# A change to a kernel

A Trainium2 kernel in Tile for eight cores. Each change is traced through the code before it is run; then its result is given, and at the end why.

## The inputs

From the reference program:

~~~python
kernel_name = 'mk_adj_preln_d2_adj_512_bb5bd6'
~~~

The reference program's inputs, by name, type and shape, before any split over the cores:

~~~text
x: bfloat16 [64, 256, 512]
adj: bfloat16 [64, 256, 256]
L0_gnn_Wq_w: bfloat16 [512, 512]
L0_gnn_Wq_b: bfloat16 [512]
L0_gnn_Wk_w: bfloat16 [512, 512]
L0_gnn_Wk_b: bfloat16 [512]
L0_gnn_Wv_w: bfloat16 [512, 512]
L0_gnn_Wv_b: bfloat16 [512]
L1_gnn_W: bfloat16 [512, 512]
L1_gnn_b: bfloat16 [512]
~~~

## The kernel

This version passes the check below.

~~~python
from concourse import bass, mybir
from concourse.libnrt import (
    PhysicalAddress,
    get_dma_mask_from_physical,
    logical_to_physical_core_id,
)
BF = mybir.dt.bfloat16
F32 = mybir.dt.float32
ACT = mybir.ActivationFunctionType
ALU = mybir.AluOpType
P = 128
NB = 8
N = 256
D = 512
R = 8
EPS = 1e-5
RD = D ** -0.5
SPLIT = [(NB - 2, 0), (NB - 1, 0), (NB - 1, 3)]
EW = D // R
MS = 5 * EW
def input_shard_spec():
    ax = ("core_a", "core_b", "hbm")
    return {"x": (ax, None, None), "adj": (ax, None, None), "L0_gnn_Wk_w": (None, ax)}
def _phys_of_rank(arm, r):
    base = arm.logical - arm.logical % 8
    return logical_to_physical_core_id(base + r, arm.node_id_4, trn_type="TRN2")
def kernel(tc, ins, outs):
    nc = tc.nc
    x, adj = ins["x"], ins["adj"]
    out = outs[0]
    outr = out.rearrange("(r g) (p t) d -> g p r t d", r=R, t=2)
    with (
        tc.tile_pool(name="const", bufs=1) as const,
        tc.tile_pool(name="io", bufs=4) as io,
        tc.tile_pool(name="wk", bufs=2) as wk,
        tc.tile_pool(name="small", bufs=4) as small,
        tc.tile_pool(name="ps", bufs=1, space=bass.MemoryType.PSUM) as ps,
    ):
        E_ = mybir.EngineType
        order = tc.manual_schedule(engines={E_.PE, E_.Activation, E_.DVE, E_.Pool, E_.SP})
        with order:
            _body(nc, tc, ins, x, adj, outr, const, io, wk, small, ps)
def _body(nc, tc, ins, x, adj, outr, const, io, wk, small, ps):
    nc.scalar.preload_act_table_set("natural_log_exp_and_others")
    zeros = const.tile([P, D], BF, name="zeros")
    nc.vector.memset(zeros[:], 0.0)
    ident = const.tile([P, P], BF, name="ident")
    nc.vector.memset(ident[:], 1.0)
    bq = const.tile([P, 4], BF, name="bq")
    nc.gpsimd.dma_start(out=bq[:], in_=ins["L0_gnn_Wq_b"].rearrange("(p t) -> p t", t=4))
    nc.gpsimd.affine_select(
        out=ident[:], in_=ident[:], pattern=[[-1, P]], compare_op=ALU.is_equal,
        fill=0.0, base=0, channel_multiplier=1,
    )
    ones = const.tile([P, 1], BF, name="ones")
    nc.vector.memset(ones[:], 1.0)
    epst = const.tile([P, 1], F32, name="epst")
    nc.vector.memset(epst[:], EPS)
    ident2 = const.tile([P, 2, N], BF, name="ident2")
    nc.gpsimd.memset(ident2[:], 0.0)
    for t in range(2):
        nc.gpsimd.tensor_copy(ident2[:, t, t * P:(t + 1) * P], ident[:])
    w1 = const.tile([P, 4, D], BF, name="w1")
    bv = const.tile([P, D], BF, name="bv")
    b1 = const.tile([P, D], BF, name="b1")
    M = const.tile([P, D, 5], BF, name="M")
    u = const.tile([P, 4], F32, name="u")
    wvT = const.tile([P, 4, D], BF, name="wvT")
    xs, adjs = [], []
    def load_x(g):
        xt = io.tile([P, 2, D], BF, name="xt")
        src = x[g].rearrange("(p t) d -> p t d", t=2)
        if g == 0:
            for t in range(2):
                nc.sync.dma_start(out=xt[:, t, :], in_=src[:, t, :])
        else:
            nc.sync.dma_start(out=xt[:], in_=src)
        xs.append(xt)
    def load_adj(g, at=None):
        at = io.tile([P, 2, N], BF, name="at") if at is None else at
        nc.sync.dma_start(out=at[:], in_=adj[g].rearrange("(p t) d -> p t d", t=2))
        adjs.append(at)
    def psum(name="big"):
        return ps.tile([P, 512], F32, name=name, tag="big", bufs=5)
    def tiny(name):
        return ps.tile([P, 8], F32, name=name, tag="tiny", bufs=1)
    def trp(name):
        return ps.tile([P, 8, P], BF, name=name, tag="tr", bufs=2)
    def flat(t):
        return t.rearrange("p a b -> p (a b)")
    def inv_sqrt(dst, src, bias):
        nc.scalar.activation(dst, src, ACT.Ln, bias=bias)
        nc.scalar.activation(dst, dst, ACT.Exp, scale=-0.5)
    S = [dict() for _ in range(NB)]
    def bn(src, between=lambda: None):
        st = small.tile([P, 2, 6], F32, name="st")
        mv = small.tile([P, 2, 2], F32, name="mv")
        nc.vector.bn_stats(st[:, 0, :], src[:, 0, :])
        between()
        nc.vector.bn_stats(st[:, 1, :], src[:, 1, :])
        for t in range(2):
            nc.vector.bn_aggr(mv[:, t, :], st[:, t, :])
        return mv
    def rstd(mv):
        rs = small.tile([P, 2], F32, name="rs")
        inv_sqrt(rs[:], mv[:, :, 1], epst[:])
        return rs
    def ln1_stats(g):
        s = S[g]
        s["mv1"] = bn(xs[g])
    def ln1_apply(g):
        s = S[g]
        if "rs1" not in s:
            s["rs1"] = rstd(s["mv1"])
        xn = s["xn"] = wk.tile([P, 2, D], BF, name="xn")
        for t in range(2):
            nc.vector.tensor_scalar(out=xn[:, t, :], in0=xs[g][:, t, :], scalar1=s["mv1"][:, t, 0:1], scalar2=s["rs1"][:, t:t + 1], op0=ALU.subtract, op1=ALU.mult)
    def make_xb(g):
        s = S[g]
        xb = s["xb"] = wk.tile([P, 2, D], BF, name="xb")
        for t in range(2):
            nc.gpsimd.tensor_tensor(out=xb[:, t, :], in0=xs[g][:, t, :], in1=bv[:], op=ALU.add)
    def degrees(g):
        s = S[g]
        deg = small.tile([P, 2], F32, name="deg")
        junk = wk.tile([P, 2, N], BF, name="junk", bufs=1)
        for t in range(2):
            nc.scalar.activation(junk[:, t, :], adjs[g][:, t, :], ACT.Copy, accum_out=deg[:, t:t + 1])
        dis = s["dis"] = small.tile([P, 2], F32, name="dis")
        inv_sqrt(dis[:], deg[:], 1.0)
        disb = s["disb"] = small.tile([P, 2], BF, name="disb")
        nc.scalar.activation(disb[:], dis[:], ACT.Copy)
    def trans_h(g):
        s = S[g]
        hT = s["hT"] = wk.tile([P, 4, N], BF, name="hT")
        pt = trp("pt")
        for t in range(2):
            for dt in range(4):
                nc.tensor.transpose(pt[:, dt * 2 + t, :], s["xn"][:, t, dt * P:(dt + 1) * P], ident[:])
        return hT, pt
    def relu_act(hT, pt):
        nc.scalar.activation(flat(hT[:]), flat(pt[:]), ACT.Relu)
    def relu_dve(hT, pt):
        nc.vector.tensor_scalar(out=flat(hT[:]), in0=flat(pt[:]), scalar1=0.0, scalar2=None, op0=ALU.max)
    def trans_adj(g):
        s = S[g]
        pa = trp("pa")
        for kt in range(2):
            for qt in range(2):
                nc.tensor.transpose(pa[:, kt * 2 + qt, :], adjs[g][:, qt, bass.ds(kt, P, step=2)], ident[:])
        adjT = s["adjT"] = wk.tile([P, 2, N], BF, name="adjT", bufs=3)
        nc.vector.tensor_copy(flat(adjT[:]), flat(pa[:, 0:4, :]))
        ahT = s["ahT"] = wk.tile([P, 2, N], BF, name="ahT", bufs=3)
        nc.gpsimd.tensor_tensor(out=ahT[:], in0=adjT[:], in1=ident2[:], op=ALU.add)
    def bias1(g):
        s = S[g]
        pr = tiny("pr")
        for qt in range(2):
            for kt in range(2):
                nc.tensor.matmul(pr[:, qt:qt + 1], s["adjT"][:, kt, qt * P:(qt + 1) * P], s["disb"][:, kt:kt + 1], start=kt == 0, stop=kt == 1)
        rb = s["rb"] = small.tile([P, 2], F32, name="rb")
        nc.vector.tensor_tensor(out=rb[:], in0=pr[:, 0:2], in1=s["dis"][:], op=ALU.add)
        nc.vector.tensor_tensor(out=rb[:], in0=rb[:], in1=s["dis"][:], op=ALU.mult)
    def proj_q(g, halves=(0, 1)):
        s = S[g]
        if 0 in halves:
            s["qT"] = wk.tile([P, 4, N], BF, name="qT")
        qT = s["qT"]
        for e2 in halves:
            pq = psum()
            for e1 in range(2):
                e = e2 * 2 + e1
                for dt in range(4):
                    nc.tensor.matmul(pq[:, e1 * N:(e1 + 1) * N], M[:, e * P:(e + 1) * P, dt], s["hT"][:, dt, :], start=dt == 0, stop=dt == 3)
            for e1 in range(2):
                e = e2 * 2 + e1
                nc.scalar.activation(qT[:, e, :], pq[:, e1 * N:(e1 + 1) * N], ACT.Identity, bias=u[:, e:e + 1])
    def proj_v(g, kt):
        s = S[g]
        if kt == 0:
            s["V"] = wk.tile([P, 2, D], BF, name="V")
        pv = psum()
        for dt in range(4):
            nc.tensor.matmul(pv[:], s["hT"][:, dt, kt * P:(kt + 1) * P], wvT[:, dt, :], start=dt == 0, stop=dt == 3)
        if "vsum" in s:
            nc.scalar.activation(s["V"][:, kt, :], pv[:], ACT.Copy, accum_out=s["vsum"][:, kt:kt + 1])
        else:
            nc.scalar.activation(s["V"][:, kt, :], pv[:], ACT.Copy)
    def scores(g):
        s = S[g]
        pS = psum()
        for kt in range(2):
            for e in range(4):
                nc.tensor.matmul(pS[:, kt * N:(kt + 1) * N], s["hT"][:, e, kt * P:(kt + 1) * P], s["qT"][:, e, :], start=e == 0, stop=e == 3)
        E = wk.tile([P, 2, N], BF, name="E", bufs=1)
        nc.scalar.activation(flat(E[:]), pS[:], ACT.Exp)
        pT = s["pT"] = wk.tile([P, 2, N], BF, name="pT")
        nc.vector.tensor_tensor(out=pT[:], in0=E[:], in1=s["adjT"][:], op=ALU.mult)
    def attend(g):
        s = S[g]
        V, pT = s["V"], s["pT"]
        ty = tiny("ty")
        for qt in range(2):
            for kt in range(2):
                nc.tensor.matmul(ty[:, qt:qt + 1], pT[:, kt, qt * P:(qt + 1) * P], ones[:], start=kt == 0, stop=kt == 1)
        rsum = small.tile([P, 2], F32, name="rsum")
        nc.vector.reciprocal(rsum[:], ty[:, 0:2])
        x1 = s["x1"] = wk.tile([P, 2, D], BF, name="x1")
        for qt in range(2):
            po = psum()
            for kt in range(2):
                nc.tensor.matmul(po[:], pT[:, kt, qt * P:(qt + 1) * P], V[:, kt, :], start=kt == 0, stop=kt == 1)
            nc.vector.scalar_tensor_tensor(out=x1[:, qt, :], in0=po[:], scalar=rsum[:, qt:qt + 1], in1=s["xb"][:, qt, :], op0=ALU.mult, op1=ALU.add)
    def last_means(g):
        s = S[g]
        vm = s["vm"] = small.tile([P, 2, 2], BF, name="vm", bufs=1)
        for i, c in ((0, -1.0 / D), (1, -RD / D)):
            nc.gpsimd.tensor_scalar(out=vm[:, :, i], in0=s["vsum"][:], scalar1=c, scalar2=None, op0=ALU.mult)
    def attend_last(g, first_half, second_half):
        s = S[g]
        V, pT = s["V"], s["pT"]
        ty = tiny("ty")
        for qt in range(2):
            for kt in range(2):
                nc.tensor.matmul(ty[:, qt:qt + 1], pT[:, kt, qt * P:(qt + 1) * P], ones[:], start=kt == 0, stop=kt == 1)
        rsum = small.tile([P, 2], F32, name="rsum")
        nc.vector.reciprocal(rsum[:], ty[:, 0:2])
        first_half(0)
        x1 = s["x1"] = wk.tile([P, 2, D], BF, name="x1")
        nm = small.tile([P, 2], F32, name="nm", bufs=1)
        for t in range(2):
            po = psum()
            for kt in range(2):
                nc.tensor.matmul(po[:], pT[:, kt, t * P:(t + 1) * P], V[:, kt, :], start=kt == 0, stop=kt == 1)
            nc.vector.scalar_tensor_tensor(out=x1[:, t, :], in0=po[:], scalar=rsum[:, t:t + 1], in1=s["xb"][:, t, :], op0=ALU.mult, op1=ALU.add)
            if t == 0:
                first_half(1)
                for kt in range(2):
                    nc.tensor.matmul(ty[:, 4:6], pT[:, kt, 0:P], s["vm"][:, kt, :], start=kt == 0, stop=kt == 1)
                nc.vector.scalar_tensor_tensor(out=nm[:], in0=ty[:, 4:6], scalar=rsum[:, 0:1], in1=s["nm0"][:], op0=ALU.mult, op1=ALU.add)
        h2 = s["h2"] = wk.tile([P, 2, D], BF, name="h2")
        ahS = s["ahS"] = wk.tile([P, 2, N], BF, name="ahS")
        st = small.tile([P, 2, 6], F32, name="st")
        mv = small.tile([P, 2, 2], F32, name="mv")
        rs = small.tile([P, 2], F32, name="rs")
        junk = wk.tile([P, 2, N], BF, name="junk", bufs=1)
        quarters = [next(second_half), next(second_half)]
        next(second_half)
        second_half.send(quarters[0])
        nc.scalar.activation(flat(junk[:]), x1[:, 0, :], ACT.Square, scale=RD, bias=nm[:, 1:2], accum_out=mv[:, 0, 1:2])
        second_half.send(quarters[1])
        nc.vector.bn_stats(st[:, 1, :], x1[:, 1, :])
        nc.vector.bn_aggr(mv[:, 1, :], st[:, 1, :])
        inv_sqrt(rs[:], mv[:, :, 1], epst[:])
        nc.vector.tensor_scalar(out=h2[:, 0, :], in0=x1[:, 0, :], scalar1=nm[:, 0:1], scalar2=0.0, op0=ALU.add, op1=ALU.max)
        nc.vector.tensor_scalar(out=h2[:, 1, :], in0=x1[:, 1, :], scalar1=mv[:, 1, 0:1], scalar2=0.0, op0=ALU.subtract, op1=ALU.max)
        for t in range(2):
            nc.vector.tensor_scalar(out=ahS[:, t, :], in0=s["ahT"][:, t, :], scalar1=rs[:, t:t + 1], scalar2=s["dis"][:, t:t + 1], op0=ALU.mult, op1=ALU.mult)
    def ln2_center(g, between=lambda: None):
        s = S[g]
        x1 = s["x1"]
        mv = s["mv2"] = bn(x1)
        between()
        h2 = s["h2"] = wk.tile([P, 2, D], BF, name="h2")
        for t in range(2):
            nc.vector.tensor_scalar(out=h2[:, t, :], in0=x1[:, t, :], scalar1=mv[:, t, 0:1], scalar2=0.0, op0=ALU.subtract, op1=ALU.max)
    def ln2_scale(g):
        s = S[g]
        rs = rstd(s["mv2"])
        ahS = s["ahS"] = wk.tile([P, 2, N], BF, name="ahS")
        for t in range(2):
            nc.vector.tensor_scalar(out=ahS[:, t, :], in0=s["ahT"][:, t, :], scalar1=rs[:, t:t + 1], scalar2=s["dis"][:, t:t + 1], op0=ALU.mult, op1=ALU.mult)
    def make_x1b(g):
        s = S[g]
        x1b = s["x1b"] = wk.tile([P, 2, D], BF, name="x1b")
        for t in range(2):
            tb = wk.tile([P, D], BF, name="tb", bufs=1)
            nc.gpsimd.tensor_scalar(out=tb[:], in0=b1[:], scalar1=s["rb"][:, t:t + 1], scalar2=0.0, op0=ALU.mult, op1=ALU.add)
            nc.gpsimd.tensor_tensor(out=x1b[:, t, :], in0=tb[:], in1=s["x1"][:, t, :], op=ALU.add)
    def scaled_b1(g):
        tb = wk.tile([P, 2, D], BF, name="xn")
        for t in range(2):
            nc.gpsimd.tensor_scalar(out=tb[:, t, :], in0=b1[:], scalar1=S[g]["rb"][:, t:t + 1], scalar2=0.0, op0=ALU.mult, op1=ALU.add)
        return tb
    def aggregate_rows(g):
        s = S[g]
        tT = s["tT"] = wk.tile([P, 4, N], BF, name="tT")
        for it in range(2):
            pf = [psum(), psum()]
            for jt in range(2):
                for f in range(4):
                    nc.tensor.matmul(pf[f // 2][:, f % 2 * P:(f % 2 + 1) * P], s["h2"][:, jt, f * P:(f + 1) * P], s["ahS"][:, jt, it * P:(it + 1) * P], start=jt == 0 and f % 2 == 0, stop=jt == 1 and f % 2 == 1)
            for i in range(2):
                nc.scalar.activation(tT[:, 2 * i:2 * i + 2, it * P:(it + 1) * P], pf[i][:, 0:N].rearrange("p (a b) -> p a b", a=2), ACT.Copy)
    def finish_out_pool(g, it, pw, c0, c1, halves):
        s = S[g]
        half = halves[:, it * 2 + c0 // 256, :]
        nc.scalar.activation(half, pw[:, c0:c1], ACT.Copy, scale=s["dis"][:, it:it + 1])
        nc.gpsimd.tensor_tensor(out=s["ot"][:, it, c0:c1], in0=half, in1=s["x1b"][:, it, c0:c1], op=ALU.add)
    def aggregate(g):
        s = S[g]
        tT = s["tT"] = wk.tile([P, 4, N], BF, name="tT")
        for f2 in range(2):
            pf = psum()
            for f1 in range(2):
                f = f2 * 2 + f1
                for jt in range(2):
                    nc.tensor.matmul(pf[:, f1 * N:(f1 + 1) * N], s["h2"][:, jt, f * P:(f + 1) * P], s["ahS"][:, jt, :], start=jt == 0, stop=jt == 1)
            nc.scalar.activation(flat(tT[:, f2 * 2:f2 * 2 + 2, :]), pf[:], ACT.Copy)
    def mix(g, it, c0, c1):
        s = S[g]
        pw = psum()
        for f in range(4):
            nc.tensor.matmul(pw[:, c0:c1], s["tT"][:, f, it * P:(it + 1) * P], w1[:, f, c0:c1], start=f == 0, stop=f == 3)
        return pw
    def finish_out(g, it, pw, c0, c1):
        s = S[g]
        if it == 0 and c0 == 0:
            s["ot"] = wk.tile([P, 2, D], BF, name="ot", bufs=3)
        nc.vector.scalar_tensor_tensor(out=s["ot"][:, it, c0:c1], in0=pw[:, c0:c1], scalar=s["dis"][:, it:it + 1], in1=s["x1b"][:, it, c0:c1], op0=ALU.mult, op1=ALU.add)
    wq = const.tile([P, 4, D], BF, name="wq")
    wks = const.tile([P, 4, EW], BF, name="wks")
    wv = const.tile([P, 4, D], BF, name="wv")
    bqr = const.tile([P, 4, P], BF, name="bqr")
    mine = const.tile([P, EW, 5], BF, name="mine")
    load_x(0)
    nc.sync.dma_start(out=wq[:], in_=ins["L0_gnn_Wq_w"].rearrange("(p t) d -> p t d", t=4))
    nc.sync.dma_start(out=wks[:], in_=ins["L0_gnn_Wk_w"].rearrange("(p t) d -> p t d", t=4))
    for t in (0, 2):
        nc.sync.dma_start(out=wv[:, t:t + 2, :], in_=ins["L0_gnn_Wv_w"].rearrange("(t p) d -> p t d", p=P)[:, t:t + 2, :])
    load_x(1)
    with tc.tile_pool(name="land", bufs=1) as land:
        recv = [land.tile([P, R - 1, 2, D], BF, name=f"recv{g}") for g in range(NB)]
        chunks = {g: [(0, 2, 0, D)] for g in range(NB)}
        chunks[NB - 3] = [(0, 1, 0, D), (1, 2, 0, D)]
        chunks[NB - 2] = [(t, t + 1, c, c + 256) for t in range(2) for c in (0, 256)]
        chunks[NB - 1] = [(t, t + 1, c, c + 256) for t in range(2) for c in (0, 256)]
        sem_of = {}
        nsem = 1
        for g in range(NB):
            for k in range(len(chunks[g])):
                halves_of = [(0, 64), (64, P)] if NB - 4 <= g <= NB - 3 or (g, k) in SPLIT else [(0, P)]
                sem_of[g, k] = [(p0, p1, nsem + i) for i, (p0, p1) in enumerate(halves_of)]
                nsem += len(halves_of)
        done_of = {NB - 2: nsem, NB - 1: nsem}
        nsem += 1
        def send(cc, g, ks):
            ot = S[g]["ot"]
            last = g == NB - 1
            for arm in tc.SwitchCoreId([mybir.EngineType.Pool, mybir.EngineType.SP], n=256):
                r = arm.logical % 8
                root = _phys_of_rank(arm, 0)
                if r == 0:
                    inc = 0
                    for q in range(1, 8):
                        inc += bin(get_dma_mask_from_physical(_phys_of_rank(arm, q), root)).count("1")
                    def collect(b, k):
                        lo, hi, c0, c1 = chunks[b][k]
                        for p0, p1, sem in sem_of[b, k]:
                            cc.wait_inc(cc.sems[sem], inc, acquire=[recv[b][p0:p1, :, lo:hi, c0:c1]])
                            nc.sync.dma_start(out=outr[b][p0:p1, 1:, lo:hi, c0:c1], in_=recv[b][p0:p1, :, lo:hi, c0:c1])
                    def store(b, ks):
                        lo, c0 = (min(chunks[b][k][i] for k in ks) for i in (0, 2))
                        hi, c1 = (max(chunks[b][k][i] for k in ks) for i in (1, 3))
                        nc.sync.dma_start(out=outr[b][:, 0, lo:hi, c0:c1], in_=S[b]["ot"][:, lo:hi, c0:c1])
                    plan = {
                        (NB - 2, 2): [],
                        (NB - 2, 3): [(store, (2, 3)), (collect, 2), (collect, 3)],
                        (NB - 1, 0): [(store, (0, 1)), (collect, 0), (store, (2, 3)), (collect, 1), (collect, 2), (collect, 3)],
                    }
                    for act, k in plan.get((g, ks[0]), [(store, ks)] + [(collect, k) for k in ks]):
                        act(g, k)
                else:
                    to = PhysicalAddress.from_phys(root, node_id=arm.node_id_4)
                    mask = get_dma_mask_from_physical(arm.pa.phys, root)
                    for k in ks:
                        lo, hi, c0, c1 = chunks[g][k]
                        for p0, p1, sem in sem_of[g, k]:
                            cc.remote_dma(
                                recv[g][p0:p1, r - 1, lo:hi, c0:c1], ot[p0:p1, lo:hi, c0:c1], remote_sem=cc.sems[sem], pid=to.pnc, routing_id=to.rid,
                                dma_engine_mask=mask, local_sem=cc.sems[done_of[g]] if g in done_of else None,
                            )
                    if last:
                        pieces = sum(len(sems) for (b, _), sems in sem_of.items() if b in done_of)
                        cc.wait_inc(
                            cc.sems[done_of[g]], pieces * bin(mask).count("1"),
                            acquire_for_writing=[S[b]["ot"][:] for b in done_of], block_collective=True,
                        )
        with tc.collective(
            replica_groups=[list(range(8))], shared_outs=[M[:]] + [t[:] for t in recv], sems=nsem
        ) as cc:
            warm = psum("warm")
            for _ in range(8):
                nc.tensor.matmul(warm[:], zeros[:, 0:P], zeros[:], start=True, stop=True)
            ln1_stats(0)
            nc.gpsimd.tensor_copy(bqr[:], bq[:].unsqueeze(2).to_broadcast([P, 4, P]))
            pm = psum()
            for dt in range(4):
                for o in range(4):
                    nc.tensor.matmul(pm[:, dt * EW:(dt + 1) * EW], wq[:, o, dt * P:(dt + 1) * P], wks[:, o, :], start=o == 0, stop=o == 3)
            for o in range(4):
                nc.tensor.matmul(pm[:, 4 * EW:MS], bqr[:, o, :], wks[:, o, :], start=o == 0, stop=o == 3)
            s0 = S[0]
            s0["rs1"] = rstd(s0["mv1"])
            nc.scalar.activation(mine[:].rearrange("p e j -> p j e"), pm[:, 0:MS].rearrange("p (j e) -> p j e", j=5), ACT.Copy)
            cc.remote_dma_broadcast_einops(
                M[:].rearrange("p (r e) j -> p r (e j)", r=R), flat(mine[:]), remote_sem=cc.sems[0], repeat="R p f -> S p R f",
            )
            at0 = io.tile([P, 2, N], BF, name="at")
            nc.gpsimd.memset(at0[:, 0, 0:2], 0.0)
            load_adj(0, at0)
            load_x(2)
            load_adj(1)
            nc.sync.dma_start(out=bv[:], in_=ins["L0_gnn_Wv_b"][:].partition_broadcast(P))
            load_adj(2)
            nc.sync.dma_start(out=w1[:], in_=ins["L1_gnn_W"].rearrange("(t p) d -> p t d", p=P))
            nc.sync.dma_start(out=b1[:], in_=ins["L1_gnn_b"][:].partition_broadcast(P))
            cc.wait_inc(cc.sems[0], 16, acquire=[M[:]])
            ln1_apply(0)
            relu_dve(*trans_h(0))
            for o2 in (0, 2):
                for d2 in (0, 2):
                    pt = ps.tile([P, 8, P], BF, name="ptb", tag="big", bufs=5)
                    for o in range(2):
                        for dt in range(2):
                            nc.tensor.transpose(pt[:, dt * 2 + o, :], wv[:, o2 + o, (d2 + dt) * P:(d2 + dt + 1) * P], ident[:])
                    to, frm = wvT[:, d2:d2 + 2, o2 * P:(o2 + 2) * P], pt[:, 0:4, :].rearrange("p (a b) c -> p a (b c)", a=2)
                    if o2 == 0:
                        nc.scalar.activation(to, frm, ACT.Copy)
                    else:
                        nc.vector.tensor_copy(to, frm)
            proj_v(0, 0)
            ln1_stats(1)
            ud = psum("ud")[:].rearrange("p (a b) -> p a b", a=4)
            nc.vector.tensor_tensor(
                out=ud, in0=M[:, :, 4].rearrange("p (a b) -> p a b", a=4),
                in1=ident[:].unsqueeze(1).to_broadcast([P, 4, P]), op=ALU.mult,
            )
            nc.vector.tensor_reduce(out=u[:], in_=ud, op=ALU.add, axis=mybir.AxisListType.X)
            ln1_apply(1)
            proj_v(0, 1)
            proj_q(0)
            h1 = trans_h(1)
            relu_dve(*h1)
            make_xb(0)
            trans_adj(0)
            degrees(0)
            S[2]["mv1"] = bn(xs[2], lambda: scores(0))
            trans_adj(1)
            proj_v(1, 0)
            proj_q(1, (0,))
            attend(0)
            ln2_center(0, lambda: ln1_apply(2))
            make_xb(1)
            make_xb(2)
            for g in range(NB):
                a, b = g + 1, g + 2
                if g + 3 < NB:
                    load_x(g + 3)
                    load_adj(g + 3)
                if g == 0:
                    proj_q(a, (1,))
                    ln2_scale(g)
                    proj_v(a, 1)
                    bias1(g)
                    hb = trans_h(b)
                    relu_act(*hb)
                    make_x1b(g)
                    scores(a)
                    aggregate(g)
                    trans_adj(b)
                    degrees(a)
                    attend(a)
                    ln2_center(a)
                    degrees(b)
                    for t in range(2):
                        finish_out(g, t, mix(g, t, 0, D), 0, D)
                    bias1(a)
                elif g < NB - 1:
                    make_x1b(g)
                    send(cc, g - 1, [len(chunks[g - 1]) - 1])
                    proj_q(a, (0,))
                    ln2_scale(g)
                    proj_q(a, (1,))
                    if b < NB:
                        ln1_stats(b)
                    if a == NB - 1:
                        S[a]["vsum"] = small.tile([P, 2], F32, name="vsum", bufs=1)
                    proj_v(a, 0)
                    bias1(a)
                    if b < NB:
                        scores(a)
                        ln1_apply(b)
                        make_xb(b)
                        aggregate(g)
                        proj_v(a, 1)
                        hb = trans_h(b)
                        trans_adj(b)
                        relu_act(*hb)
                    else:
                        tb7 = scaled_b1(a)
                        nmb = small.tile([P, 1], F32, name="nmb", bufs=1)
                        junk = wk.tile([P, 2, N], BF, name="junk", bufs=1)
                        nc.scalar.activation(flat(junk[:]), bv[:], ACT.Copy, scale=-1.0 / D, accum_out=nmb[:])
                        nm0 = S[a]["nm0"] = small.tile([P, 2], F32, name="nm0", bufs=1)
                        nc.vector.tensor_scalar(out=nm0[:, 0:1], in0=nmb[:], scalar1=S[a]["mv1"][:, 0, 0:1], scalar2=None, op0=ALU.subtract)
                        nc.vector.tensor_scalar(out=nm0[:, 1:2], in0=nm0[:, 0:1], scalar1=RD, scalar2=None, op0=ALU.mult)
                        scores(a)
                        aggregate(g)
                        proj_v(a, 1)
                        last_means(a)
                else:
                    for _ in range(2):
                        nc.tensor.matmul(warm[:], zeros[:, 0:P], zeros[:], start=True, stop=True)
                    aggregate_rows(g)
                    S[g]["x1b"] = wk.tile([P, 2, D], BF, name="x1b")
                    for t in range(2):
                        nc.vector.tensor_tensor(out=S[g]["x1b"][:, t, :], in0=tb7[:, t, :], in1=S[g]["x1"][:, t, :], op=ALU.add)
                if 0 < g < NB - 2:
                    finish_out(g, 0, mix(g, 0, 0, D), 0, D)
                    if len(chunks[g]) == 2:
                        send(cc, g, [0])
                    attend(a)
                    ln2_center(a)
                    degrees(b)
                    finish_out(g, 1, mix(g, 1, 0, D), 0, D)
                elif g == NB - 2:
                    halves = wk.tile([P, 4, N], BF, name="qT")
                    def first_half(k):
                        finish_out(g, 0, mix(g, 0, k * 256, k * 256 + 256), k * 256, k * 256 + 256)
                        if k == 1:
                            send(cc, g, [0, 1])
                    def second_half():
                        for k in range(2):
                            c = k * 256
                            yield mix(g, 1, c, c + 256)
                        for k in range(2):
                            c = k * 256
                            finish_out_pool(g, 1, (yield), c, c + 256, halves)
                            send(cc, g, [2 + k])
                        yield
                    attend_last(a, first_half, second_half())
                elif g:
                    for k, (lo, hi, c0, c1) in enumerate(chunks[g]):
                        pw = mix(g, lo, c0, c1)
                        finish_out(g, lo, pw, c0, c1)
                    send(cc, g, range(len(chunks[g])))
~~~

## The check

Each version is built for the chip and then run in the instruction-level simulator with its race detector on. The run must end, and the outputs must be finite and agree with the reference within bounds. A version can fail by a data race, a semaphore race, a deadlock, NaN or inf, wrong values, a read of memory that it has not written, or a refusal by the build. The simulator fills memory that was never written with NaN and refuses most reads of bytes that still belong to an earlier tile. Tile gives a tile its slot at its first write; tiles of one tag take their slots in the order in which the code first writes them, while other ready work may be reordered; a deadlock over slots is found when the kernel is built.

## Change 1, to the kernel above

~~~diff
--- before.py
+++ after.py
@@ -225,7 +225,7 @@
                 nc.tensor.matmul(ty[:, qt:qt + 1], pT[:, kt, qt * P:(qt + 1) * P], ones[:], start=kt == 0, stop=kt == 1)
         rsum = small.tile([P, 2], F32, name="rsum")
         nc.vector.reciprocal(rsum[:], ty[:, 0:2])
-        first_half(0)
+        first_half()
         x1 = s["x1"] = wk.tile([P, 2, D], BF, name="x1")
         nm = small.tile([P, 2], F32, name="nm", bufs=1)
         for t in range(2):
@@ -234,7 +234,6 @@
                 nc.tensor.matmul(po[:], pT[:, kt, t * P:(t + 1) * P], V[:, kt, :], start=kt == 0, stop=kt == 1)
             nc.vector.scalar_tensor_tensor(out=x1[:, t, :], in0=po[:], scalar=rsum[:, t:t + 1], in1=s["xb"][:, t, :], op0=ALU.mult, op1=ALU.add)
             if t == 0:
-                first_half(1)
                 for kt in range(2):
                     nc.tensor.matmul(ty[:, 4:6], pT[:, kt, 0:P], s["vm"][:, kt, :], start=kt == 0, stop=kt == 1)
                 nc.vector.scalar_tensor_tensor(out=nm[:], in0=ty[:, 4:6], scalar=rsum[:, 0:1], in1=s["nm0"][:], op0=ALU.mult, op1=ALU.add)
@@ -244,11 +243,8 @@
         mv = small.tile([P, 2, 2], F32, name="mv")
         rs = small.tile([P, 2], F32, name="rs")
         junk = wk.tile([P, 2, N], BF, name="junk", bufs=1)
-        quarters = [next(second_half), next(second_half)]
-        next(second_half)
-        second_half.send(quarters[0])
         nc.scalar.activation(flat(junk[:]), x1[:, 0, :], ACT.Square, scale=RD, bias=nm[:, 1:2], accum_out=mv[:, 0, 1:2])
-        second_half.send(quarters[1])
+        second_half()
         nc.vector.bn_stats(st[:, 1, :], x1[:, 1, :])
         nc.vector.bn_aggr(mv[:, 1, :], st[:, 1, :])
         inv_sqrt(rs[:], mv[:, :, 1], epst[:])
@@ -292,11 +288,15 @@
                     nc.tensor.matmul(pf[f // 2][:, f % 2 * P:(f % 2 + 1) * P], s["h2"][:, jt, f * P:(f + 1) * P], s["ahS"][:, jt, it * P:(it + 1) * P], start=jt == 0 and f % 2 == 0, stop=jt == 1 and f % 2 == 1)
             for i in range(2):
                 nc.scalar.activation(tT[:, 2 * i:2 * i + 2, it * P:(it + 1) * P], pf[i][:, 0:N].rearrange("p (a b) -> p a b", a=2), ACT.Copy)
-    def finish_out_pool(g, it, pw, c0, c1, halves):
-        s = S[g]
-        half = halves[:, it * 2 + c0 // 256, :]
-        nc.scalar.activation(half, pw[:, c0:c1], ACT.Copy, scale=s["dis"][:, it:it + 1])
-        nc.gpsimd.tensor_tensor(out=s["ot"][:, it, c0:c1], in0=half, in1=s["x1b"][:, it, c0:c1], op=ALU.add)
+    def over_degree(g, it):
+        s = S[g]
+        inv = small.tile([P, 1], F32, name="inv", bufs=1)
+        nc.vector.reciprocal(inv[:], s["dis"][:, it:it + 1])
+        y = s["y"] = wk.tile([P, D], BF, name="y", bufs=1)
+        nc.gpsimd.tensor_scalar(out=y[:], in0=s["x1b"][:, it, :], scalar1=inv[:], scalar2=0.0, op0=ALU.mult, op1=ALU.add)
+    def finish_out_act(g, it, pw, c0, c1):
+        s = S[g]
+        nc.scalar.activation(s["ot"][:, it, c0:c1], pw[:, c0:c1], ACT.Copy, scale=s["dis"][:, it:it + 1])
     def aggregate(g):
         s = S[g]
         tT = s["tT"] = wk.tile([P, 4, N], BF, name="tT")
@@ -307,11 +307,13 @@
                 for jt in range(2):
                     nc.tensor.matmul(pf[:, f1 * N:(f1 + 1) * N], s["h2"][:, jt, f * P:(f + 1) * P], s["ahS"][:, jt, :], start=jt == 0, stop=jt == 1)
             nc.scalar.activation(flat(tT[:, f2 * 2:f2 * 2 + 2, :]), pf[:], ACT.Copy)
-    def mix(g, it, c0, c1):
+    def mix(g, it, c0, c1, below=None):
         s = S[g]
         pw = psum()
+        if below is not None:
+            nc.tensor.matmul(pw[:, c0:c1], ident[:], below[:, c0:c1], start=True, stop=False)
         for f in range(4):
-            nc.tensor.matmul(pw[:, c0:c1], s["tT"][:, f, it * P:(it + 1) * P], w1[:, f, c0:c1], start=f == 0, stop=f == 3)
+            nc.tensor.matmul(pw[:, c0:c1], s["tT"][:, f, it * P:(it + 1) * P], w1[:, f, c0:c1], start=f == 0 and below is None, stop=f == 3)
         return pw
     def finish_out(g, it, pw, c0, c1):
         s = S[g]
@@ -344,9 +346,9 @@
                 nsem += len(halves_of)
         done_of = {NB - 2: nsem, NB - 1: nsem}
         nsem += 1
-        def send(cc, g, ks):
-            ot = S[g]["ot"]
-            last = g == NB - 1
+        def send(cc, *gs, ks=None):
+            last = NB - 1 in gs
+            pieces = [(g, k) for g in gs for k in ks or range(len(chunks[g]))]
             for arm in tc.SwitchCoreId([mybir.EngineType.Pool, mybir.EngineType.SP], n=256):
                 r = arm.logical % 8
                 root = _phys_of_rank(arm, 0)
@@ -363,27 +365,29 @@
                         lo, c0 = (min(chunks[b][k][i] for k in ks) for i in (0, 2))
                         hi, c1 = (max(chunks[b][k][i] for k in ks) for i in (1, 3))
                         nc.sync.dma_start(out=outr[b][:, 0, lo:hi, c0:c1], in_=S[b]["ot"][:, lo:hi, c0:c1])
-                    plan = {
-                        (NB - 2, 2): [],
-                        (NB - 2, 3): [(store, (2, 3)), (collect, 2), (collect, 3)],
-                        (NB - 1, 0): [(store, (0, 1)), (collect, 0), (store, (2, 3)), (collect, 1), (collect, 2), (collect, 3)],
-                    }
-                    for act, k in plan.get((g, ks[0]), [(store, ks)] + [(collect, k) for k in ks]):
+                    if last:
+                        plan = [(store, NB - 2, (0, 1))] + [(collect, NB - 2, k) for k in (0, 1)] + [(store, NB - 2, (2, 3))]
+                        plan += [(collect, NB - 2, k) for k in (2, 3)] + [(store, NB - 1, (0, 1)), (collect, NB - 1, 0), (store, NB - 1, (2, 3))]
+                        plan += [(collect, NB - 1, k) for k in (1, 2, 3)]
+                    else:
+                        (g,) = gs
+                        plan = [(store, g, ks)] + [(collect, g, k) for k in ks]
+                    for act, g, k in plan:
                         act(g, k)
                 else:
                     to = PhysicalAddress.from_phys(root, node_id=arm.node_id_4)
                     mask = get_dma_mask_from_physical(arm.pa.phys, root)
-                    for k in ks:
+                    for g, k in pieces:
                         lo, hi, c0, c1 = chunks[g][k]
                         for p0, p1, sem in sem_of[g, k]:
                             cc.remote_dma(
-                                recv[g][p0:p1, r - 1, lo:hi, c0:c1], ot[p0:p1, lo:hi, c0:c1], remote_sem=cc.sems[sem], pid=to.pnc, routing_id=to.rid,
+                                recv[g][p0:p1, r - 1, lo:hi, c0:c1], S[g]["ot"][p0:p1, lo:hi, c0:c1], remote_sem=cc.sems[sem], pid=to.pnc, routing_id=to.rid,
                                 dma_engine_mask=mask, local_sem=cc.sems[done_of[g]] if g in done_of else None,
                             )
                     if last:
-                        pieces = sum(len(sems) for (b, _), sems in sem_of.items() if b in done_of)
+                        sent = sum(len(sems) for (b, _), sems in sem_of.items() if b in done_of)
                         cc.wait_inc(
-                            cc.sems[done_of[g]], pieces * bin(mask).count("1"),
+                            cc.sems[done_of[NB - 1]], sent * bin(mask).count("1"),
                             acquire_for_writing=[S[b]["ot"][:] for b in done_of], block_collective=True,
                         )
         with tc.collective(
@@ -478,7 +482,7 @@
                     bias1(a)
                 elif g < NB - 1:
                     make_x1b(g)
-                    send(cc, g - 1, [len(chunks[g - 1]) - 1])
+                    send(cc, g - 1, ks=[len(chunks[g - 1]) - 1])
                     proj_q(a, (0,))
                     ln2_scale(g)
                     proj_q(a, (1,))
@@ -509,6 +513,7 @@
                         aggregate(g)
                         proj_v(a, 1)
                         last_means(a)
+                        over_degree(g, 1)
                 else:
                     for _ in range(2):
                         nc.tensor.matmul(warm[:], zeros[:, 0:P], zeros[:], start=True, stop=True)
@@ -519,29 +524,23 @@
                 if 0 < g < NB - 2:
                     finish_out(g, 0, mix(g, 0, 0, D), 0, D)
                     if len(chunks[g]) == 2:
-                        send(cc, g, [0])
+                        send(cc, g, ks=[0])
                     attend(a)
                     ln2_center(a)
                     degrees(b)
                     finish_out(g, 1, mix(g, 1, 0, D), 0, D)
                 elif g == NB - 2:
-                    halves = wk.tile([P, 4, N], BF, name="qT")
-                    def first_half(k):
-                        finish_out(g, 0, mix(g, 0, k * 256, k * 256 + 256), k * 256, k * 256 + 256)
-                        if k == 1:
-                            send(cc, g, [0, 1])
+                    def first_half():
+                        for k in range(2):
+                            c = k * 256
+                            finish_out(g, 0, mix(g, 0, c, c + 256), c, c + 256)
                     def second_half():
                         for k in range(2):
                             c = k * 256
-                            yield mix(g, 1, c, c + 256)
-                        for k in range(2):
-                            c = k * 256
-                            finish_out_pool(g, 1, (yield), c, c + 256, halves)
-                            send(cc, g, [2 + k])
-                        yield
-                    attend_last(a, first_half, second_half())
+                            finish_out_act(g, 1, mix(g, 1, c, c + 256, S[g]["y"]), c, c + 256)
+                    attend_last(a, first_half, second_half)
                 elif g:
                     for k, (lo, hi, c0, c1) in enumerate(chunks[g]):
                         pw = mix(g, lo, c0, c1)
                         finish_out(g, lo, pw, c0, c1)
-                    send(cc, g, range(len(chunks[g])))
+                    send(cc, NB - 2, NB - 1)
~~~

### Trace

1. Inventory, in diff order.
- `attend_last`: `first_half` is called once, before `x1` is written. The generator's quarters are gone, and `second_half()` runs after the ACT Square.
- `finish_out_pool` gives way to `over_degree` (new tags `inv` in `small`, `y` in `wk`, both bufs=1) and `finish_out_act` (ACT, PSUM to `ot`).
- `mix` gains `below`, an identity matmul that opens the group.
- `send` takes several groups; the root plan and the sender loop use `(g, k)` pairs, and `pieces` becomes `sent`.
- The call for g-1 uses `ks=`. `over_degree(6, 1)` follows `last_means`.
- `halves` (tag `qT`) is removed. The sends for 6 are removed, and one `send(cc, 6, 7)` ends the kernel.

2. Arithmetic of the new path. Before: out = dis·pw + x1b. Now y = x1b/dis, PSUM = y + tT·w1, and ot = dis·PSUM, which is the same sum. `ident[:]` is symmetric, so `ident.T @ y` is y. The extra bf16 rounding of y is relative to x1b/dis and is scaled back by dis, so it is about one bf16 rounding of x1b. Values hold.

3. Is the accumulation group right? For c=0: the identity matmul on `pw[:, 0:256]` has start=True, then f=0 has `start=f == 0 and below is None` = False, and f=3 stops. For c=256 `psum()` gives another tile and bank. The zero region is cleared once per group, by its first matmul. With `below=None` the flags are as before. Five matmuls land on the same columns in TensorE order.

4. Who writes `y` before it is read? `make_x1b(6)` fills `x1b[:, 1, :]` on Pool at the top of g=6. `over_degree(6,1)` then reads `s["dis"]`, written by `degrees(6)` in trip g=4 (b=6). DVE writes `inv`, Pool reads it as a [P,1] F32 scalar, and Tile supplies the cross-engine wait. `y` is first read by `mix(6,1,...)` later. Both tags have one tile in the whole run, so no slot waits. All Pool operands are SBUF. ACT reads PSUM and writes bf16 to SBUF, which is legal.

5. Do the `big` slots deadlock? There are 5, and `warm` keeps one until its last matmuls at g=7, leaving four. In `attend_last` the first writes run: mix c=0, mix c=256, po t=0, po t=1, mix c=0, mix c=256. The fifth needs the first one's DVE evacuation, issued in `first_half` before either po's evacuation. The sixth needs the second's. The DVE ops ahead of them depend only on earlier PE work. Then ACT reads the two late banks after the Square, whose `nm` comes from DVE and the `ty[:, 4:6]` matmuls, both issued before it. No cycle appears.

6. Does the reused `ty` bank conflict? `ty[:, 0:2]` is read by reciprocal, then `ty[:, 4:6]` is started in the same tile. That pair is untouched by the diff, and Tile serialises engines on one bank.

7. Is `ot` complete and still held? `finish_out(6, 0, ..., c=0)` creates it under `it == 0 and c0 == 0`; ACT writes row 1 in both column halves. Tag `ot` has 3 slots: 5, 6 and 7 occupy them. `send(cc, 5, ks=[1])` is at g=6. Tiles 6 and 7 are then read by the final send. Nothing later asks for an `ot` slot.

8. Semaphore counts. Chunks of 6: four with (6,0) split gives 5 pieces. Chunks of 7: (7,0) and (7,3) split gives 6. `sent` = 11 and the sender loop, with `ks=None`, covers all four k of both groups: 11 remote DMAs, each adding the mask's bit count to one `done_of` semaphore. The wait is 11·bits. Each receive semaphore belongs to one (g,k,half) and is waited once with `inc`.

9. Root plan: store 6 (0,1), collect 0, 1, store (2,3), collect 2, 3, then store 7 (0,1), collect 0, store (2,3), collect 1, 2, 3. Every one of the eight chunks is collected once. For an ordinary group `(g,) = gs` works and `ks` is a list. Senders do not wait on the root's stores or collects. No name is read before assignment.

10. Space. The old `halves` lived inside tag `qT` (2048 B), which stays, so nothing is freed. Bytes per partition:
- const: zeros 1024, ident 256, ident2 1024, w1 4096, bv 1024, b1 1024, M 5120, wvT 4096, wq 4096, wks 512, wv 4096, bqr 1024, mine 640 = 28032. The four tiny ones (bq, ones, epst, u) padded to 32 B are 128.
- io: 4·(2048+1024) = 12288.
- wk: nine tags at 2·2048 (xn, xb, hT, qT, V, x1, h2, x1b, tT) = 36864; pT and ahS 4096; junk, E, tb 3072; adjT and ahT 6144; ot 6144. Sum 56320.
- land: 8·(7·2·512·2) = 8·14336 = 114688.
- small: st 4·64 = 256; mv, rs, deg, dis, disb, rb, rsum 7·128 = 896; vm, nm, vsum, nmb, nm0 160. Sum 1312.
Total before: 28032+128+12288+56320+114688+1312 = 212768.

11. The limit: the Trainium skill, on the SBUF size, gives 224 KiB active less 16 KiB of DMA-descriptor scratch, about 208 KiB = 212992 B. The old kernel leaves 224 B, which matches its `bufs=1` on 32-byte tiles and its borrowing of tags `xn` and `qT`.

12. Growth: `y` is [P, 512] bf16 = 1024 B, `inv` 32 B. New total 213824 B, which is 832 B above 212992. Does a pool close first? `land` is opened while const, io, wk and small are all open, so all coexist. Could padding be absent? Unpadded, the tiny const tiles are 30 B and small is 468 B, for a new total of 211328+30+468+1028 = 212854, which would be close to about 208 KiB. Tiles are padded to 32 B per partition, so the padded sum governs; the exact allocator is not printed, which leaves some doubt.

13. Weighing: dataflow, PSUM groups, slots and semaphore counts close. The one fault found is the new `y` tag, asked of a memory with 224 B left. It is met at build, before any simulation. The forecast is a refusal for lack of SBUF space; if the limit is slightly larger, the version would pass.

Verdict before the run: the build refuses it (chance of passing: 32 in 100).

### Result

The version was refused by the build.

~~~text
ValueError: Not enough space for pool "land" with 112 kb per partition, max_allocated=0 in MemoryType.SB. There was 111.03125 kb per partition left
Pool allocated at kernel.py:392
~~~

## Trying a fix

Step 12 found it: tags `y` and `inv` add 1056 B. The message leaves `land` 111.03125 of its 112 kb, 992 B short, so 64 B were spare before. Both tiles must borrow existing tags: `tb`, idle after `make_x1b(6)`, and the four-slot `rsum`.

~~~diff
--- before.py
+++ after.py
@@ -291,7 +291,7 @@
     def over_degree(g, it):
         s = S[g]
-        inv = small.tile([P, 1], F32, name="inv", bufs=1)
+        inv = small.tile([P, 1], F32, name="rsum")
         nc.vector.reciprocal(inv[:], s["dis"][:, it:it + 1])
-        y = s["y"] = wk.tile([P, D], BF, name="y", bufs=1)
+        y = s["y"] = wk.tile([P, D], BF, name="tb", bufs=1)
         nc.gpsimd.tensor_scalar(out=y[:], in0=s["x1b"][:, it, :], scalar1=inv[:], scalar2=0.0, op0=ALU.mult, op1=ALU.add)
     def finish_out_act(g, it, pw, c0, c1):
~~~

Neither tile now adds a byte, so `land` gets its 112 kb with 64 B spare, as before the change. `y` waits only for the Pool reads of `tb` in `make_x1b(6)`, and no later `tb` is requested. `rsum` rotates over four slots whose readers are already issued. The remaining risk is a second fault in the merged final send or its semaphore counts, which the refusal hid; the trace's counts close at 11, so a pass is likely. Chance of passing: 87 in 100.

The patched version passed the check.

The build now accepts the version and the check passes, send and semaphore counts included; it was not run on a chip. The patch cures the fault for the check and gives up no part of the change. "Both tiles must borrow existing tags" is false: `tb` alone frees 1024 B against 992 B. "`y` waits only for the Pool reads" is false: its write also needs `inv` from DVE.

## Why change 1 failed

The rule, that pools open together must fit in what is left of a partition, comes from the message. Before the change 64 B to spare protected these lines. Dropping `halves` freed nothing, because it used `name="qT"`, whose slots `proj_q` still needs. The `tb` tag is free for `y` because both `tb` tiles of `make_x1b(6)` are consumed by their Pool adds before `y` is written in the same trip, and trip 7 does not call `make_x1b`.

On a chip. The build refuses this version, so no program exists and nothing reaches a chip.

The trace in hindsight. Steps 10 to 12 decided it, with the right cause. Some of their numbers are false. Step 11, "leaves 224 B": the message gives 113696 + 1056 − 114688 = 64 B. Step 13 repeats the 224 B. Step 12, "832 B above 212992": the shortfall is 114688 − 113696 = 992 B. Both miss the same 160 B. The tile sums recount correctly (98080 B before "land" without the new tags), so either something in no printed tile takes 160 B or the limit is that much lower; the print does not show which. Step 12's doubt whether padding is absent does not change this: with the same 160 B taken off, the unpadded total of 212854 does not fit either. Step 5, "The DVE ops ahead of them depend only on earlier PE work", is false: the reciprocal in `over_degree` reads `dis` from ACT, and `finish_out` itself reads `x1b` from Pool. That work is issued earlier too, so the step's conclusion of no cycle stands, and the patched version builds and passes.

To carry over. When a change adds a tag, adds slots to one or enlarges its largest tile, add up every tag of all the pools open together, in bytes with padding and times its slots, and compare with the space of a partition. A removed tile that only borrowed a tag, and was no larger than the tag's largest other tile, frees nothing, and a sum that ends within a few hundred bytes of the limit should allow for space that no printed tile shows.
